# A change to a kernel

A Trainium2 kernel in raw Bass for eight cores. Each change is traced through the code before it is run; then its result is given, and at the end why.

## The inputs

From the reference program:

~~~python
kernel_name = 'mk_sandwich_d2_jaxref_r8_2bdd86'
~~~

The reference program's inputs, by name, type and shape, before any split over the cores:

~~~text
L0_attn_x: float32 [8, 512, 128]
L0_attn_Wq: float32 [128, 128]
L0_attn_gq: float32 [128]
L0_attn_bq: float32 [128]
L0_attn_Wk: float32 [128, 128]
L0_attn_gk: float32 [128]
L0_attn_bk: float32 [128]
L0_attn_Wv: float32 [128, 128]
L0_attn_gv: float32 [128]
L0_attn_bv: float32 [128]
L0_attn_Wp: float32 [128, 128]
L0_attn_bp: float32 [128]
L0_ffn_gate_w: float32 [16, 128]
L0_ffn_w1: float32 [16, 64, 128]
L0_ffn_w2: float32 [16, 128, 64]
L0_ffn_sfc1: float32 [256, 128]
L0_ffn_sfc2: float32 [256, 128]
L0_ffn_sfc3: float32 [128, 256]
L1_attn_W_Q: float32 [128, 128]
L1_attn_W_K: float32 [128, 128]
L1_attn_W_V: float32 [128, 128]
L1_attn_W_K_prime: float32 [128, 128]
L1_attn_W_O: float32 [128, 128]
L1_attn_alpha: float32 []
L1_ffn_wqkv: float32 [2, 128, 1536]
L1_ffn_q_scale: float32 [2, 64]
L1_ffn_k_scale: float32 [2, 64]
L1_ffn_wo: float32 [2, 512, 128]
L1_ffn_ln_g: float32 [2, 128]
L1_ffn_ln_b: float32 [2, 128]
L1_ffn_w1: float32 [2, 128, 682]
L1_ffn_b1: float32 [2, 682]
L1_ffn_w2: float32 [2, 341, 128]
L1_ffn_b2: float32 [2, 128]
~~~

## The kernel

This version passes the check below. Parts that the changes do not touch are left out, as marked.

~~~python
from contextlib import ExitStack
import numpy as np
import concourse.bass as bass
from concourse import mybir
ALU = mybir.AluOpType
ACT = mybir.ActivationFunctionType
AX = mybir.AxisListType
F32 = mybir.dt.float32
F32R = mybir.dt.float32r
BF16 = mybir.dt.bfloat16
U32 = mybir.dt.uint32
P = 128
B, N, D = 8, 512, 128
T = N // P
TILES = B * T
REST = TILES - T
CHUNKS = 4
CHUNK = REST // CHUNKS
EPS = 1e-5
NEG = -1e30
EXPERTS, HID_E, SHARED = 16, 64, 256
UNITS = SHARED // P + EXPERTS * HID_E // P
HEADS, HD = 16, 8
G = HEADS // 4
LAYERS, LH, LD = 2, 8, 64
INNER = LH * LD
PAIRS = LH // 2
BACK = 64
HID_F = 341
FF = [(0, 128), (128, 128), (256, HID_F - 256)]
def build(nc, x, wl0, gb, bp, gate, ew_a, ew_u, ew_d, wl1, alpha, wqkv, qks, wo, lngb, fw1, fb1, fw2, fb2,
          c_mat, c_sel, c_band, c_small, c_rot, c_place, out):
    ctx = ExitStack()
    with ctx:
        def sb(name, shape, dt=F32):
            return ctx.enter_context(nc.sbuf_tensor(name, shape, dt))
        def signal(name):
            return ctx.enter_context(nc.semaphore(name))
        ps = ctx.enter_context(nc.psum_tensor("ps", [P, 8, 512], F32))
        arena = ctx.enter_context(nc.sbuf_tensor("arena", [P, 8192], F32))
        arena2 = ctx.enter_context(nc.sbuf_tensor("arena2", [P, TILES * (D + 1)], F32))
        def part(start, *dims, arena=arena):
            names = "abcdef"[:len(dims)]
            size = int(np.prod(dims))
            flat = arena[:, start:start + size]
            if len(dims) == 1:
                return flat
            return flat.rearrange(f"p ({' '.join(names)}) -> p {' '.join(names)}", **dict(zip(names, dims)))
# ... lines 49 to 76 left out
        ident_r = sb("ident_r", [P, P], F32R)
# ... lines 78 to 129 left out
        q_max = sb("q_max", [P, G, N], F32R)
# ... lines 131 to 133 left out
        mx = sb("mx", [P, 2, T, P], F32R)
# ... lines 135 to 215 left out
        s_vps = signal("s_vps")
        s_vaug = signal("s_vaug")
        s_proj = signal("s_proj")
        s_ones = signal("s_ones")
# ... lines 220 to 224 left out
        s_aps = signal("s_aps")
        s_amax = signal("s_amax")
        s_mps = signal("s_mps")
        s_shift = signal("s_shift")
        s_sps = signal("s_sps")
        s_exp = signal("s_exp")
        s_pv = signal("s_pv")
        s_oT = signal("s_oT")
        s_ops = signal("s_ops")
        s_onrm = signal("s_onrm")
        s_att = signal("s_att")
        s_lout = signal("s_lout")
# ... lines 237 to 266 left out
        f_down = signal("f_down")
        s_final = signal("s_final")
        s_out = signal("s_out")
        out_rows = out.rearrange("(t p) d -> p t d", p=P)
        FIRST_LOADS = [(mats[:], c_mat), (w0[:], wl0)]
        LOADS = {
            "norm": [(gb_sb[:], gb), (bp_sb[:], bp)],
            "moe": [(gate_sb[:], gate), (sel_f, c_sel), (wa_sb[:], ew_a), (wu_sb[:], ew_u), (wd_sb[:], ew_d)],
            "staged": [(band_f, c_band), (rot_in, c_rot), (qks_sb[:], qks), (place_in, c_place),
                       (alpha_sb[:, 0:1], alpha)],
            "heads": [(w1_sb[:], wl1)],
            "local": [(wqkv_sb[:], wqkv), (wo_sb[:], wo),
                      (lngb_sb[:], lngb), (fw1_sb[:], fw1), (fb1_sb[:], fb1), (fw2_sb[:], fw2), (fb2_sb[:], fb2)],
        }
        FIRST_LOADED = 16 * len(FIRST_LOADS)
        LOADED = {use: 16 * len(loads) for use, loads in LOADS.items()}
        block = ctx.enter_context(nc.Block())
        STEPS = 2 * G
        STEP = 8
        EXP_AFTER = STEP + 2
        EXPS = STEP * STEPS
        BODIES = EXPS + EXP_AFTER + 6
        ALL_FIVE = -(-2 * (EXPS - EXP_AFTER) // 3) * 3
        def exp_bank(m):
            return m % 3 if m < ALL_FIVE else (m - ALL_FIVE) % 5
        KINDS = (1, 0, 2)
        TERMS = ((0, 0, 1), (0, 1, 0), (0, 1, 0))
        KIND_BANK = (0, 1, 1)
        SPREAD = 16 * 3
        TILE = 8
        AT = dict(project_k=-19, project_q=-16, project_v=-12, turn_k=-8, turn_q=-8, mask=-7, scores=-6, probs0=2,
                  probs1=4, weigh=7, output=8,
                  squares_k=-14, squares_q=-13, values=-2, copy_k=-5, copy_q=-4, exps0=-1, exps1=1, copy_probs0=6,
                  copy_probs1=6, heads=9,
                  rotate_k=-17, sums=-15, rotate_q=-14, scale_k=-13, max0=-6, max1=-2, sum0=-1, sum1=1, added=7,
                  norm_k=-15, rows_q=-14, norm_q=-12, norm0=-3, norm1=-2)
        HALF_AT = dict(turn_rows=(-20, -4), shift=(16, 43), turn_normed=(25, 51), up0=(26, 54), up1=(30, 56),
                       up2=(32, 57), down0=(36, 59), down1=(44, 63), down2=(45, 63),
                       copy_rows=(-21, 1), copy_normed=(27, 49), gelu0=(30, 57), gelu1=(39, 60), gelu2=(43, 62),
                       moments=(18, 36), normed=(20, 44), hid0=(26, 53), hid1=(28, 54), hid2=(35, 56),
                       bias=(34, 51), rows=(37, 62), last_moments=(52, 63), last_normed=(52, 66), last_added=(57, 79),
                       rstd=(18, 38), last_rstd=(61, 79))
        LAYER_SLOTS = 67
        FIRST, LAST = -21, 80
        H2 = N // 2
        sum_bank, up_bank = (0, 7), (1, 3)
        def timetable():
            return [(l, s - l * LAYER_SLOTS) for s in range(FIRST, (LAYERS - 1) * LAYER_SLOTS + LAST)
                    for l in range(LAYERS) if FIRST <= s - l * LAYER_SLOTS < LAST]
        def tile_at(n, op):
            t, r = divmod(n - AT[op], TILE)
            return t if r == 0 and 0 <= t < T else None
        def half_at(n, op):
            return HALF_AT[op].index(n) if n in HALF_AT[op] else None
        def half_no(l, t, e):
            return 2 * (l * T + t) + e + 1
        def half_norm_no(l, h):
            return 5 + 2 * l + h
        def last_norm_no(h):
            return 5 + 2 * LAYERS + h
        def turn_no(l, what, h):
            if what:
                return 5 + 4 * l + (2 if l + 1 < LAYERS else 1) * h
            return 3 + h if l == 0 else 2 + 4 * l + 2 * h
        def tiles_before(k):
            return T * (k - 1) if k <= 2 else 2 * T + 2 * (k - 3)
        def chunk_no(l, h, c):
            return 6 * l + 3 * h + c
        @block.sync
        def _(sp):
            def store_out():
                for h in range(2):
                    half = slice(2 * h, 2 * h + 2)
                    sp.wait_ge(s_final, h + 1)
                    sp.dma_start(out_rows[:, half, :], xc[:, half, :]).then_inc(s_out, 16)
            sp.dma_start(x_in[:, :, :], x[:, 0:T, :]).then_inc(p_own, 16)
            for c in range(CHUNKS):
# ... lines 344 to 348 left out
            def spread(g, kind):
                dst = q_max[:, g, :] if kind == 0 else kk[:, g, kind - 1, :]
                for r in range(3):
                    src = (near, left)[TERMS[kind][r]]
                    sp.dma_start(dst[r:P:4, :].bitcast(F32), src[32 * g:32 * g + 32, kind, :].bitcast(F32))\
                        .then_inc(s_spread[g][kind], 16)
# ... lines 355 to 370 left out
        def _(pool):
# ... lines 372 to 396 left out
            pool.wait_ge(s_disp, 1)
            pool.memset(mx[:, :, :, :].bitcast(F32), 0.0)
            pool.tensor_copy(ident_r[:, :], ident)
            pool.tensor_copy(place[:, :, :], place_in[:, :, :])
# ... lines 401 to 409 left out
            def rstd(k, m=T):
                dst = ln_rs2 if k in (2, 4) else ln_rs
                pool.wait_ge(s_var, k)
                pool.tensor_tensor(dst[:, 0:m], ln_ve[:, 0:m], half_neg[:, 0:m], ALU.pow).then_inc(s_rstd, 1)
# ... lines 414 to 419 left out
            rstd(2)
            pool.wait_ge(s_amax, 16)
            pool.tensor_copy(band[:, :, :], band_f[:, :, :])
            H = LD // 2
# ... lines 424 to 433 left out
            for g in range(G - 1):
                pool.wait_ge(s_onrm, 2 * g + 2)
                first, second = (o_nrm[:, i, :, :].rearrange("p (t j) d -> p t (j d)", t=T) for i in range(2))
                pool.tensor_tensor(att[:, :, 32 * g:32 * g + 32], first, second, ALU.add).then_inc(s_att, 1)
            rstd(3)
            rstd(4)
            def inverse_norms(l, t, c):
                pool.wait_ge(l_ss, l * T + t + 1)
                pool.tensor_tensor(rn[:, t, c, :], ssq[:, c, :], half_neg[:, 0:LH], ALU.pow)\
                    .then_inc((l_rnq, l_rnk)[c], 1)
            def q_rows(l, t):
                i = l * T + t + 1
                pool.wait_ge(l_qprod, i)
                if i >= 2:
                    pool.wait_ge(l_qps, i - 1)
                pool.tensor_tensor(qk_rows[:, 0, :], rq[:, 0, :], rq[:, 1, :], ALU.add).then_inc(l_qrow, 1)
            def norm_probs(l, t, e):
                pool.wait_ge(l_r, half_no(l, t, e))
                pool.tensor_tensor(l_p[:, e:LH:2, :], l_p[:, e:LH:2, :],
                                   l_rec[:, e:LH:2].unsqueeze(2).to_broadcast([P, PAIRS, P]), ALU.mult)\
                    .then_inc(l_pn, 1)
            for l, n in timetable():
# ... lines 456 to 473 left out
                h = half_at(n, "last_rstd")
                if h is not None and l == LAYERS - 1:
                    rstd(last_norm_no(h), 2)
        @block.scalar
        def _(act):
# ... lines 479 to 501 left out
            def columns(k, dst):
                act.wait_ge(s_turned, k)
                act.copy(dst, ps[:, 0, :]).then_inc(s_cols, 1)
# ... lines 505 to 518 left out
            def rounded(kind):
                act.wait_ge(s_proj, KINDS.index(kind) + 1)
                act.copy(near[:, kind, :], ps[:, KIND_BANK[kind], :]).then_inc(s_near, 1)
            def shifts(s):
                act.wait_ge(s_mps, s + 1)
                act.copy(q_exp[:, s % 2, :], ps[:, 7, :]).then_inc(s_shift, 1)
            def weighed(s):
                act.wait_ge(s_pv, 8 * (s + 1))
                if s >= 1:
                    act.wait_ge(s_ops, s)
                act.copy(oT[:, :], ps[:, 6, :]).then_inc(s_oT, 1)
            def exps(e, done=None):
                w, jp = divmod(e, 2)
                if jp == 0 and w >= 3:
                    act.wait_ge(s_pv, 2 * (w - 2))
                for i in range(2):
                    m = 2 * e + i
                    if i == 1 and done is not None:
                        weighed(done)
                    act.wait_ge(s_sps, m + 1)
                    act.activation(prob[:, w % 3, 2 * jp + i, :], ps[:, exp_bank(m), :], ACT.Exp,
                                   scale=HD ** -0.5).then_inc(s_exp, 1)
            def placed(i):
                act.wait_ge(s_placed, i + 1)
                dst = (kk[:, 0, 0, :], q_max[:, 0, :])[i]
                act.activation(dst, ps[:, (2, 6)[i], :], ACT.Identity, bias=(k_ones[:, 0:1], 0.0)[i]).then_inc(s_first, 1)
            rounded(KINDS[0])
            rounded(KINDS[1])
            act.wait_ge(s_ones, 1)
            placed(0)
            placed(1)
            rounded(KINDS[2])
            act.activation(scratch[:, :], zero, ACT.Exp)
            act.wait_ge(s_vone, 1)
            act.wait_ge(s_vps, 1)
            act.copy(v_aug[:, :, :, 0:HD], ps[:, 7, :].rearrange("p (t h d) -> p t h d", t=T, d=HD))\
                .then_inc(s_vaug, 1)
            for k in range(BODIES):
                e, s, r = k - EXP_AFTER, k // STEP - 1, k % STEP
                done = s - 1 if r == 4 and s >= 1 else None
                if 0 <= e < EXPS:
                    exps(e, done)
                elif done is not None:
                    weighed(done)
                if r == 0 and 0 <= s < STEPS:
                    shifts(s)
            columns(2, xT[:, :])
            act.wait_ge(s_zero, 1)
            act.wait_ge(s_w["local"], LOADED["local"])
            def columns_late(l, h):
                act.wait_ge(s_turned, turn_no(l, 0, h))
                act.copy(hT[0:64, H2 * h:H2 * h + H2], ps[0:64, sum_bank[h], H2:N])
                w = H2 - h
                act.copy(hT[64:P, H2 * h + 1:H2 * h + 1 + w], ps[64:P, sum_bank[h], H2:H2 + w])\
                    .then_inc(s_cols, 1)
            def normed_columns(l, h):
                act.wait_ge(s_turned, turn_no(l, 1, h))
                act.activation(xT[:, H2 * h:H2 * h + H2], ps[:, sum_bank[h], 0:H2], ACT.Identity,
                               bias=lngb_sb[:, l, 1:2], scale=lngb_sb[:, l, 0:1]).then_inc(s_cols, 1)
            def gelu(l, h, c):
                i, m = chunk_no(l, h, c), FF[c][1]
                act.wait_ge(f_up, i + 1)
                if i >= 2:
                    act.wait_ge(f_hid, i - 1)
                act.activation(act_h[0:m, i % 2, 0:H2], ps[0:m, up_bank[h] + c % 2, 0:H2], ACT.Gelu,
                               bias=fb1_sb[0:m, l, 1, c:c + 1]).then_inc(f_act, 1)
            def squares(l, t, c):
                i = l * T + t + 1
                if i >= 2:
                    act.wait_ge(l_ss, i - 1)
                act.wait_ge(l_qkv, 3 * (i - 1) + (2, 1)[c])
                act.activation(sq[:, c, :], ps[:, c, :], ACT.Square).then_inc(l_sq, 1)
            def values(l, t):
                i = l * T + t + 1
                act.wait_ge(l_qkv, 3 * i)
                act.copy(v_loc[:, t, :], ps[:, 2, :]).then_inc(l_v, 1)
            def turned_k(l, t):
                act.wait_ge(l_kps, l * T + t + 1)
                windows = kT[:, :, t * P:(t + 2) * P].rearrange("p a (b c) -> p a b c", c=64)
                act.copy(windows[:, :, 0:4:3, :], ps[:, 5, :].rearrange("p (a w c) -> p a w c", a=PAIRS, c=64))\
                    .then_inc(l_kT, 1)
            def turned_q(l, t):
                act.wait_ge(l_qps, l * T + t + 1)
                act.copy(qT[:, t % 2, :, :].rearrange("p a n -> p (a n)"), ps[:, 6, :]).then_inc(l_qT, 1)
            def turned_probs(l, t, e):
                act.wait_ge(l_pps, half_no(l, t, e))
                if t >= 1:
                    act.wait_ge(l_pv, l * T + t)
                act.copy(l_pT[:, e, :, :].rearrange("p a n -> p (a n)"), ps[:, 5 + e, :]).then_inc(l_pT_in, 1)
            def exps(l, t, e):
                act.wait_ge(l_max, half_no(l, t, e))
                if t >= 1:
                    act.wait_ge(l_pps, half_no(l, t - 1, e))
                for a in range(PAIRS):
                    h = 2 * a + e
                    last = act.activation(l_p[:, h, :], ps[:, 3 + e, a * P:(a + 1) * P], ACT.Exp,
                                          bias=l_nb[:, h:h + 1], scale=l_sc[:, t % 2, h:h + 1])
                last.then_inc(l_exp, 1)
            def heads_out(l, t):
                act.wait_ge(l_pv, l * T + t + 1)
                act.copy(l_oT[:, :, :].rearrange("p a n -> p (a n)"), ps[:, 7, :]).then_inc(l_o, 1)
            columns_late(0, 0)
            columns_late(0, 1)
            for l, n in timetable():
# ... lines 623 to 628 left out
                h = half_at(n, "copy_rows")
                if h is not None and l >= 1:
                    columns_late(l, h)
                t = tile_at(n, "copy_probs0")
# ... lines 633 to 660 left out
                for c in range(len(FF)):
                    h = half_at(n, f"gelu{c}")
                    if h is not None:
                        gelu(l, h, c)
                        if c == len(FF) - 1 and h == 1 and l + 1 < LAYERS:
                            act.activation(scratch[:, :], zero, ACT.Exp)
        @block.vector
        def _(dve):
            H = LD // 2
            def in_banks(first, second):
                return [ps[:, (first, second)[t // 2], t % 2 * P:(t % 2 + 1) * P] for t in range(T)]
            def moments(src, var, ready=None, count=0):
                for t in range(T):
                    if ready is not None and t % 2 == 0:
                        dve.wait_ge(ready, count + t // 2 + 1)
                    dve.bn_stats(ln_st[:, t, :], src[t])
                dve.drain()
                for t in range(T):
                    dve.bn_aggr(ln_mv[:, t, :], ln_st[:, t, :])
                dve.drain()
                dve.tensor_scalar(ln_ve[:, :], ln_mv[:, :, 1], EPS, None, ALU.add).then_inc(var, 1)
            def normed(src, dst, rows=None):
                for t in range(T):
                    tile = dve.tensor_scalar(dst[:, t, :], src[:, t, :], ln_mv[:, t, 0:1], ln_rs2[:, t:t + 1],
                                             ALU.subtract, ALU.mult)
                    if rows:
                        tile.then_inc(rows, 1)
                dve.drain()
            def residual_norm(k, src, ready, count, x_old, shifted, x_new, dst, var, rstd, rows):
                moments(src, var, ready, count)
                for t in range(T):
                    dve.scalar_tensor_tensor(shifted[:, t, :], src[t], ln_mv[:, t, 0:1], x_old[:, t, :],
                                             ALU.subtract, ALU.mult, accum_out=ln_cov[:, t:t + 1])
                dve.drain()
                dve.tensor_scalar(ln_cov[:, :], ln_cov[:, :], 2.0 / D, None, ALU.mult)
                dve.drain()
                dve.wait_ge(rstd, k)
                dve.scalar_tensor_tensor(ln_ve[:, :], ln_rs[:, :], -EPS, ln_cov[:, :], ALU.mult, ALU.add)
                dve.drain()
                dve.tensor_tensor(ln_ve[:, :], ln_ve[:, :], ln_rs[:, :], ALU.mult)
                dve.drain()
                dve.tensor_tensor(ln_ve[:, :], ln_ve[:, :], x_vk[:, :], ALU.add).then_inc(var, 1)
                for t in range(T):
                    dve.scalar_tensor_tensor(shifted[:, t, :], src[t], ln_rs[:, t:t + 1], x_old[:, t, :],
                                             ALU.mult, ALU.add)
                dve.tensor_tensor(ln_nm[:, :], ln_mv[:, :, 0], ln_rs[:, :], ALU.mult)
                dve.drain()
                dve.tensor_tensor(ln_mv[:, :, 0], ln_nm[:, :], x_mu[:, :], ALU.add)
                dve.drain()
                dve.wait_ge(rstd, k + 1)
                normed(shifted, dst, rows)
                for t in range(T):
                    dve.tensor_scalar(x_new[:, t, :], shifted[:, t, :], ln_nm[:, t:t + 1], None, ALU.subtract)
                dve.tensor_scalar(x_vk[:, :], ln_ve[:, :], 1.0, None, ALU.add)
                dve.drain()
# ... lines 716 to 720 left out
            def rest_stats(c):
                r = slice(c * CHUNK, (c + 1) * CHUNK)
                dve.wait_ge(p_rest[c], 16)
                for t in range(c * CHUNK, (c + 1) * CHUNK):
                    dve.bn_stats(r_st[:, t, :], x_rest[:, t, :])
                dve.drain()
                for t in range(c * CHUNK, (c + 1) * CHUNK):
                    dve.bn_aggr(r_mv[:, t, :], r_st[:, t, :])
                dve.drain()
                dve.tensor_scalar(r_ve[:, r], r_mv[:, r, 1], EPS, None, ALU.add).then_inc(p_var, 1)
# ... lines 731 to 764 left out
            def rows_ready(tiles):
                dve.drain().then_inc(s_rows, tiles)
# ... lines 767 to 784 left out
            def unit(n):
                dve.wait_ge(s_silu, n + 1)
                if n >= 2:
                    dve.wait_ge(s_down, n - 1)
                dve.tensor_tensor(hid[:, n % 2, :], ps[:, 3 + n % 2, :], act_h[:, n % 2, :], ALU.mult)\
                    .then_inc(s_hid, 1)
# ... lines 791 to 796 left out
            E = EXPERTS
# ... lines 798 to 809 left out
            def remainder(kind):
                dve.wait_ge(s_near, KINDS.index(kind) + 1)
                dve.tensor_tensor(left[:, kind, :], ps[:, KIND_BANK[kind], :], near[:, kind, :].bitcast(F32), ALU.subtract)\
                    .then_inc(s_left, 1)
            def maxima(n):
                s, qt, j = n // 16, n // 4 % 4, n % 4
                if s >= 2 and n % 16 == 0:
                    dve.wait_ge(s_mps, s - 1)
                dve.wait_ge(s_aps, n + 1)
                c = 32 * j + 3 + 4 * (s % 2)
                dve.tensor_reduce(mx[:, s % 2, qt, c:c + 1], ps[:, 3 + n % 3, :], AX.X, ALU.max,
                                  negate=True).then_inc(s_amax, 1)
            def output(s):
                g, a = divmod(s, 2)
                dve.wait_ge(s_ops, s + 1)
                if s >= 2 and a == 0:
                    dve.wait_ge(s_att, g)
                o = ps[:, 7, :].rearrange("p (u c) -> p u c", c=32)
                dve.reciprocal(rec[:, :], o[:, :, HD])
                dve.drain()
                dve.scalar_tensor_tensor(o_nrm[:, a, :, :], o[:, :, 0:HD], alpha_sb[:, a:a + 1],
                                         rec[:, :].unsqueeze(2).to_broadcast([P, T * 4, HD]), ALU.mult, ALU.mult)\
                    .then_inc(s_onrm, 1)
                if a == 1 and g == G - 1:
                    dve.drain()
                    first, second = (o_nrm[:, i, :, :].rearrange("p (t j) d -> p t (j d)", t=T) for i in range(2))
                    dve.tensor_tensor(att[:, :, 32 * g:32 * g + 32], first, second, ALU.add)
            dve.wait_ge(c_heads, 1)
            remainder(KINDS[0])
            remainder(KINDS[1])
            for k in range(BODIES):
                s, r = k // STEP - 1, k % STEP
                if k == 1:
                    remainder(KINDS[2])
                if k < EXPS:
                    maxima(2 * k)
                    maxima(2 * k + 1)
                if r == 7 and s >= 1:
                    output(s - 1)
            dve.wait_ge(s_att, G - 1)
            rows_ready(T)
            residual_norm(3, in_banks(1, 3), s_lout, 0, xb, o_rows, xc, y, s_var, s_rstd, s_rows)
            def half_moments(l, h):
                dve.wait_ge(l_shps, 2 * l + h + 1)
                for i in range(2):
                    dve.bn_stats(half_st[:, i, 0, :], rows_of[l][:, 2 * h + i, 0:64])
                    dve.bn_stats(half_st[:, i, 1, :], ps[:, up_bank[h], 64 * i:64 * i + 64])
                dve.drain()
                for i in range(2):
                    dve.bn_aggr(ln_mv[:, i, :], half_st[:, i, :, :].rearrange("p a s -> p (a s)"))
                dve.drain()
                dve.tensor_scalar(ln_ve[:, 0:2], ln_mv[:, 0:2, 1], EPS, None, ALU.add).then_inc(s_var, 1)
            def half_normed(l, h):
                dve.wait_ge(s_rstd, half_norm_no(l, h))
                for i in range(2):
                    for dst, src in ((xn[:, 2 * h + i, 0:64], rows_of[l][:, 2 * h + i, 0:64]),
                                     (xn[:, 2 * h + i, 64:P], ps[:, up_bank[h], 64 * i:64 * i + 64])):
                        last = dve.tensor_scalar(dst, src, ln_mv[:, i, 0:1], ln_rs[:, i:i + 1],
                                                 ALU.subtract, ALU.mult)
                    last.then_inc(s_rows, 1)
                dve.drain()
            def hidden(l, h, c):
                i, m = chunk_no(l, h, c), FF[c][1]
                dve.wait_ge(f_act, i + 1)
                if i >= 2:
                    dve.wait_ge(f_down, i - 1)
                dve.scalar_tensor_tensor(hid[0:m, i % 2, 0:H2], ps[0:m, up_bank[h] + c % 2, H2:N],
                                         fb1_sb[0:m, l, 0, c:c + 1], act_h[0:m, i % 2, 0:H2],
                                         ALU.add, ALU.mult).then_inc(f_hid, 1)
            def bias_added(l, h):
                src, dst = (v[:, 2 * h:2 * h + 2, :] for v in (rows_of[l], rows_of[l + 1]))
                dve.tensor_tensor(dst, src, fb2_sb[:, l, :].unsqueeze(1).to_broadcast([P, 2, D]), ALU.add)
            def ff_rows(l, h):
                dst = rows_of[l + 1][:, 2 * h:2 * h + 2, :]
                dve.drain()
                dve.wait_ge(f_down, chunk_no(l, h, 2) + 1)
                dve.tensor_tensor(dst, dst, ps[:, sum_bank[h], 0:H2].rearrange("p (t d) -> p t d", t=2), ALU.add)
                if l + 1 < LAYERS:
                    rows_ready(2)
                else:
                    dve.drain()
            def sums(l, t):
                i = l * T + t + 1
                dve.wait_ge(l_sq, 2 * i)
                if i >= 2:
                    dve.wait_ge(l_rnq, i - 1)
                dve.tensor_reduce(ssq[:, :, :], sq[:, :, :].rearrange("p i (h d) -> p i h d", d=LD), AX.X, ALU.add)
                dve.drain()
                dve.tensor_scalar(ssq[:, :, :], ssq[:, :, :], 1e-24, None, ALU.max).then_inc(l_ss, 1)
            def rotated(l, t, c):
                i = l * T + t + 1
                dve.wait_ge(l_sq, 2 * i - c)
                if i >= 2:
                    dve.wait_ge((l_qrow, l_krow)[c], i - 1)
                pa, pb = (rq[:, i, :].rearrange("p (h d) -> p h d", d=LD) for i in range(2)) if c == 0 else (ra, rb)
                src = ps[:, c, :].rearrange("p (h d) -> p h d", d=LD)
                cos = rot[:, l, 2 * c, t, :].unsqueeze(1).to_broadcast([P, LH, LD])
# ... lines 907 to 911 left out
                if c == 0:
                    last.then_inc(l_qprod, 1)
                else:
                    dve.drain()
                    dve.tensor_tensor(ra[:, :, :], ra[:, :, :], rb[:, :, :], ALU.add).then_inc(l_kread, 1)
            def scaled_k(l, t):
                i = l * T + t + 1
                dve.wait_ge(l_rnk, i)
                if i >= 2:
                    dve.wait_ge(l_kps, i - 1)
                dve.tensor_tensor(qk_rows[:, 1, :].rearrange("p (h d) -> p h d", d=LD), ra[:, :, :],
                                  rn[:, t, 1, :].unsqueeze(2).to_broadcast([P, LH, LD]), ALU.mult)\
                    .then_inc(l_krow, 1)
            def local_scale(l, t):
                dve.wait_ge(l_rnq, l * T + t + 1)
                dve.tensor_scalar(l_sc[:, t % 2, :], rn[:, t, 0, :], 8.0, None, ALU.mult)
            def local_max(l, t, e):
                r = slice(e, LH, 2)
                dve.wait_ge(l_s, half_no(l, t, e))
                dve.tensor_reduce(l_mx[:, r], ps[:, 3 + e, :].rearrange("p (a c) -> p a c", a=PAIRS), AX.X, ALU.max,
                                  negate=True)
                dve.drain()
                dve.tensor_tensor(l_nb[:, r], l_mx[:, r], l_sc[:, t % 2, r], ALU.mult).then_inc(l_max, 1)
            def reciprocals(l, t, e):
                r = slice(e, LH, 2)
                dve.wait_ge(l_exp, half_no(l, t, e))
                dve.tensor_reduce(l_sum[:, r], l_p[:, r, :], AX.X, ALU.add)
                dve.drain()
                dve.reciprocal(l_rec[:, r], l_sum[:, r]).then_inc(l_r, 1)
            def last_moments(h):
                for i in range(2):
                    dve.bn_stats(ln_st[:, i, :], y[:, 2 * h + i, :])
                dve.drain()
                for i in range(2):
                    dve.bn_aggr(ln_mv[:, i, :], ln_st[:, i, :])
                dve.drain()
                dve.tensor_scalar(ln_ve[:, 0:2], ln_mv[:, 0:2, 1], EPS, None, ALU.add).then_inc(s_var, 1)
            def last_normed(h):
                dve.wait_ge(s_rstd, last_norm_no(h))
                for i in range(2):
                    dve.tensor_scalar(xn[:, 2 * h + i, :], y[:, 2 * h + i, :], ln_mv[:, i, 0:1],
                                      ln_rs[:, i:i + 1], ALU.subtract, ALU.mult)
                dve.drain()
            def last_added(h):
                half = slice(2 * h, 2 * h + 2)
                dve.tensor_tensor(xc[:, half, :], xc[:, half, :], xn[:, half, :], ALU.add).then_inc(s_final, 1)
            def output_added(l, t):
                dve.wait_ge(l_wo, l * T + t + 1)
                dve.tensor_tensor(rows_of[l][:, t, :], rows_of[l][:, t, :], ps[:, 7, 0:D], ALU.add)\
                    .then_inc(l_res, 1)
# ... lines 962 to 1020 left out
        def _(pe):
            def turn(src, dst, rows=None, count=0):
                for t in range(T):
                    if rows:
                        pe.wait_ge(rows, count + (t + 1))
                    last = pe.transpose(dst[:, t * P:(t + 1) * P], src[:, t, :], ident)
                return last
            def stir(bank, times):
                for _ in range(times):
                    pe.matmul(ps[:, bank, :], calm[:, 0:P], calm[:, :], start=True, stop=True)
            pe.wait_ge(s_w0, FIRST_LOADED)
            pe.wait_ge(p_one, 1)
            def gram(i):
                last = pe.matmul(ps[:, 4, 0:D + 1], xn_all[:, i, 0:D], xn_all[:, i, :],
                                 start=(i == 0), stop=(i == TILES - 1))
                return last
# ... lines 1037 to 1048 left out
            last.then_inc(p_gram, 1)
            stir(0, 1)
            pe.wait_ge(p_cov, 1)
            for i in range(3):
                pe.matmul(ps[:, 6, i:i + 1], w0[:, i, :], cov[:, D:D + 1], start=True, stop=True)
            pe.matmul(ps[:, 5, 0:3 * D], cov[:, 0:D], w0[:, 0:3, :].rearrange("p i d -> p (i d)"),
                      start=True, stop=True).then_inc(p_wcov, 1)
            stir(0, 2)
            pe.wait_ge(p_prod, 1)
            for i in range(3):
                last = pe.matmul(ps[:, 7, i:i + 1], wcov[:, i, :], one, start=True, stop=True)
            last.then_inc(p_diag, 1)
            stir(0, 16)
            pe.wait_ge(s_sig, 1)
            for t in range(T):
                last = pe.transpose(ps[:, 3, t * P:(t + 1) * P], sig[:, 2, t * P:(t + 1) * P], ident)
            last.then_inc(a_turned, 1)
            stir(0, 3)
            pe.wait_ge(a_cols, 1)
            for t in range(T):
# ... lines 1069 to 1071 left out
            for bank in (3, 5):
                pe.matmul(ps[:, bank, 0:2 * P], ident, bp_sb[:, :].unsqueeze(1).to_broadcast([P, 2, D]),
                          start=True, stop=False, skip_group_check=True)
            pe.wait_ge(s_vv, 1)
            pe.matmul(ps[:, 4, P:2 * P], vv[:, :], w0[:, 3, :], start=True, stop=True).then_inc(s_vvwps, 1)
            stir(0, 1)
            pe.wait_ge(s_vvw, 1)
            pe.wait_ge(s_qk, 1)
            for t in range(T):
                last = pe.matmul(ps[:, (3, 5)[t // 2], t % 2 * P:(t % 2 + 1) * P], sig[:, 0, t * P:(t + 1) * P],
                                 vvw[:, :], start=False, stop=True, skip_group_check=True)
                if t % 2 == 1:
                    last.then_inc(s_oput, 1)
            def turn_rows(k, src):
                turn(src, ps[:, 0, :], s_rows, tiles_before(k)).then_inc(s_turned, 1)
            stir(0, 10)
            pe.wait_ge(a_var, 1)
            stir(0, 10)
            pe.wait_ge(a_var, 2)
            stir(0, 5)
            turn(xn, ps[:, 0, :], a_rows).then_inc(a_turned, 1)
            stir(7, 2)
            pe.wait_ge(a_cols, 2)
            pe.wait_ge(s_w["moe"], LOADED["moe"])
# ... lines 1096 to 1100 left out
            def down(n):
                pe.wait_ge(s_hid, n + 1)
                for t in range(T):
                    last = pe.matmul(ps[:, (7, 6)[t // 2], t % 2 * P:(t % 2 + 1) * P],
                                     hid[:, n % 2, t * P:(t + 1) * P], wd_sb[:, n, :],
                                     start=(n == 0 and t % 2 == 0), stop=(n == UNITS - 1), skip_group_check=True)
                    if t == T - 1 or n == UNITS - 1 and t % 2 == 1:
                        last.then_inc(s_down, 1)
            for n in range(UNITS):
# ... lines 1110 to 1118 left out
                if n < 2:
                    last = pe.matmul(ps[:, 3 + n % 2, :], wu_sb[:, n, :], xT[:, :], start=True, stop=True)
                else:
                    if n == 2:
                        pe.wait_ge(s_dispT, 1)
# ... lines 1124 to 1127 left out
            down(UNITS - 1)
            stir(0, 8)
            pe.wait_ge(s_var, 1)
            stir(0, 10)
            pe.wait_ge(s_var, 2)
            stir(0, 5)
            turn_rows(1, xn)
            stir(5, 3)
            pe.wait_ge(s_cols, 1)
            pe.wait_ge(c_heads, 1)
            pe.wait_ge(s_w["heads"], LOADED["heads"])
            def project_heads(kind):
                pe.matmul(ps[:, KIND_BANK[kind], :], w1_sb[:, kind, :], xT[:, :], start=True, stop=True).then_inc(s_proj, 1)
            def scores_for_maxima(n):
                s, qt, j = n // 16, n // 4 % 4, n % 4
                g, a = divmod(s, 2)
                r = slice(32 * j, 32 * j + 32)
                if n % 16 == 0:
                    if g == 0:
                        pe.wait_ge(s_first, 2)
                    else:
                        pe.wait_ge(s_spread[g][0], SPREAD)
                    if g or a:
                        pe.wait_ge(s_spread[g][1 + a], SPREAD)
                if n >= 3:
                    pe.wait_ge(s_amax, n - 2)
                pe.matmul(ps[:, 3 + n % 3, :], q_max[r, g, qt * P:(qt + 1) * P], kk[r, g, a, :],
                          start=True, stop=True).then_inc(s_aps, 1)
            def turn_maxima(s):
                g, a = divmod(s, 2)
                stir(7, 2)
                pe.matmul(ps[:, 7, :], ident_r[:, :], q_max[:, g, :], start=True, stop=False, skip_group_check=True)
                pe.wait_ge(s_amax, 16 * (s + 1))
                for qt in range(T):
                    last = pe.matmul(ps[:, 7, qt * P:(qt + 1) * P], mx[:, a, qt, :], ident_r[:, :],
                                     start=False, stop=True, skip_group_check=True)
                last.then_inc(s_mps, 1)
            def scores_for_exps(m):
                w, j = divmod(m, 4)
                s, kt = divmod(w, 4)
                g, a = divmod(s, 2)
                if m % 16 == 0:
                    pe.wait_ge(s_shift, s + 1)
                if 3 <= m < ALL_FIVE + 3:
                    pe.wait_ge(s_exp, m - 2)
                elif m >= ALL_FIVE + 5:
                    pe.wait_ge(s_exp, m - 4)
                r = slice(32 * j, 32 * j + 32)
                pe.matmul(ps[:, exp_bank(m), :], kk[r, g, a, kt * P:(kt + 1) * P], q_exp[r, a, :],
                          start=True, stop=True).then_inc(s_sps, 1)
            def weigh(w, h):
                s, kt = divmod(w, 4)
                half = slice(h * (N // 2), (h + 1) * (N // 2))
                pe.wait_ge(s_exp, 4 * w + 4)
                if kt == 0 and h == 0 and s >= 1:
                    pe.wait_ge(s_oT, s)
                for j in range(4):
                    last = pe.matmul(ps[32 * j:32 * j + 32, 6, half], v_aug[:, kt, 4 * (s // 2) + j, :],
                                     prob[:, w % 3, j, half], start=(kt == 0 and h == 0), stop=(kt == T - 1),
                                     skip_group_check=True)
                last.then_inc(s_pv, 1)
            def turn_output(s):
                pe.wait_ge(s_oT, s + 1)
                for t in range(T):
                    last = pe.transpose(ps[:, 7, t * P:(t + 1) * P], oT[:, t * P:(t + 1) * P], ident)
                last.then_inc(s_ops, 1)
            def project_values():
                for t in range(T):
                    last = pe.matmul(ps[:, 7, t * P:(t + 1) * P], xT[:, t * P:(t + 1) * P], w1_sb[:, 3, :],
                                     start=True, stop=True)
                last.then_inc(s_vps, 1)
            def place_first(i):
                kind, bank = KINDS[i], (2, 6)[i]
                pe.wait_ge(s_near, i + 1)
                pe.matmul(ps[:, bank, :], place[:, 2 * i, :], near[:, kind, :], start=True, stop=False)
                pe.wait_ge(s_left, i + 1)
                pe.matmul(ps[:, bank, :], place[:, 2 * i + 1, :], left[:, kind, :], start=False, stop=True)\
                    .then_inc(s_placed, 1)
            project_heads(KINDS[0])
            project_heads(KINDS[1])
            stir(6, 1)
            place_first(0)
            stir(6, 2)
            place_first(1)
            stir(7, 3)
            free = (s_vaug, 1)
            for k in range(BODIES):
                e, s, r = k - EXP_AFTER, k // STEP - 1, k % STEP
                for i in range(2):
                    if k < EXPS:
                        scores_for_maxima(2 * k + i)
                    if 0 <= e < EXPS:
                        scores_for_exps(2 * e + i)
                if k == 0:
                    project_heads(KINDS[2])
                if k == 1:
                    project_values()
                if e < 3:
                    stir(6, 3)
                if k > EXPS and e < EXPS:
                    stir(5, 2)
                if 3 <= e < EXPS + 3:
                    weigh((e - 3) // 2, (e - 3) % 2)
                if r == 0 and 0 <= s < STEPS:
                    pe.wait_ge(*free)
                    turn_maxima(s)
                    free = (s_shift, s + 1)
                if r == 7 and s >= 1:
                    pe.wait_ge(*free)
                    turn_output(s - 1)
                    free = (s_onrm, s)
            stir(2, 5)
            turn_rows(2, att)
            stir(2, 2)
            pe.wait_ge(s_cols, 2)
            for t in range(T):
                last = pe.matmul(ps[:, (1, 3)[t // 2], t % 2 * P:(t % 2 + 1) * P], xT[:, t * P:(t + 1) * P],
                                 w1_sb[:, 4, :], start=True, stop=True)
                if t % 2 == 1:
                    last.then_inc(s_lout, 1)
            stir(2, 6)
            pe.wait_ge(s_var, 3)
            stir(2, 10)
            pe.wait_ge(s_var, 4)
            stir(2, 5)
            def turn_half(l, what, h):
                k = turn_no(l, what, h)
                src = (rows_of[l], xn)[what]
                for i in range(2):
                    pe.wait_ge(s_rows, tiles_before(k) + i + 1)
                    o = H2 * (1 - what) + P * i
                    last = pe.transpose(ps[:, sum_bank[h], o:o + P], src[:, 2 * h + i, :], ident)
                last.then_inc(s_turned, 1)
            def project(l, t, c):
                i = l * T + t + 1
                if i >= 2:
                    pe.wait_ge((l_qprod, l_kread, l_v)[c], i - 1)
                pe.matmul(ps[:, c, :], hT[:, t * P:(t + 1) * P], wqkv_sb[:, l, c, :],
                          start=True, stop=True).then_inc(l_qkv, 1)
            def turn_q_or_k(l, t, c):
                i = l * T + t + 1
                rows, turned = ((l_qrow, l_qps), (l_krow, l_kps))[c]
                pe.wait_ge(rows, i)
                for a in range(PAIRS):
                    last = pe.transpose(ps[:, 6 - c, a * P:(a + 1) * P], qk_rows[:, c, a * P:(a + 1) * P], ident)
                last.then_inc(turned, 1)
            def local_masks(l, t):
                if l or t:
                    pe.wait_ge(l_exp, 2 * (l * T + t))
                if l and not t:
                    pe.wait_ge(f_hid, chunk_no(l - 1, 1, 2) + 1)
                masked = band[:, 0 if t else 1, :].unsqueeze(1).to_broadcast([P, PAIRS, P])
                for e in range(2):
                    pe.matmul(ps[:, 3 + e, :].rearrange("p (a c) -> p a c", a=PAIRS), ident_bf[:, :], masked,
                              start=True, stop=False, skip_group_check=True)
            def local_scores(l, t):
                pe.wait_ge(l_qT, l * T + t + 1)
                pe.wait_ge(l_kT, l * T + t + 1)
                windows = kT[:, :, t * P:(t + 2) * P].rearrange("p a (b c) -> p a b c", c=64)
                for a in range(PAIRS):
                    for w in range(2):
                        for e in range(2):
                            d, q = slice(64 * e, 64 * e + 64), slice(64 * w, 64 * w + 64)
                            last = pe.matmul(ps[q, 3 + e, a * P:(a + 1) * P].rearrange("p (b c) -> p b c", c=64),
                                             qT[d, t % 2, a, q], windows[d, a, 0:2, :] if w == 0 else windows[d, a, 0:4:3, :],
                                             start=False, stop=(a == PAIRS - 1), skip_group_check=True)
                            if a == PAIRS - 1 and w == 1:
                                last.then_inc(l_s, 1)
            def turn_probs(l, t, e):
                if t + 1 < T:
                    pe.wait_ge((l_kT, l_qT)[e], l * T + t + 2)
                if e == 0:
                    stir(5, 1)
                pe.wait_ge(l_pn, half_no(l, t, e))
                for a in range(PAIRS):
                    last = pe.transpose(ps[:, 5 + e, a * P:(a + 1) * P], l_p[:, 2 * a + e, :], ident)
                last.then_inc(l_pps, 1)
            def local_weigh(l, t):
                pe.wait_ge(l_pT_in, half_no(l, t, 1))
                pe.wait_ge(l_mix[t], 16 * (2 if t else 1) * (l + 1))
                if t >= 1:
                    pe.wait_ge(l_res, l * T + t)
                for a in range(PAIRS):
                    for w in range(2):
                        for e in range(2):
                            h, q = 2 * a + e, slice(64 * w, 64 * w + 64)
                            last = pe.matmul(ps[64 * e:64 * e + 64, 7, a * P + 64 * w:a * P + 64 * w + 64],
                                             (v_mix, v_loc)[w][:, t, h * LD:(h + 1) * LD], l_pT[:, e, a, q],
                                             start=(a == 0 and w == 0), stop=(a == PAIRS - 1 and w == 1),
                                             skip_group_check=True)
                last.then_inc(l_pv, 1)
            def output_rows(l, t):
                pe.wait_ge(l_o, l * T + t + 1)
                for a in range(PAIRS):
                    last = pe.matmul(ps[:, 7, 0:D], l_oT[:, a, :], wo_sb[:, l, a, :],
                                     start=(a == 0), stop=(a == PAIRS - 1))
                last.then_inc(l_wo, 1)
            def shift_upper(l, h):
                pe.wait_ge(l_res, l * T + 2 * h + 2)
                up, v = up_bank[h], rows_of[l]
                pe.matmul(ps[:, up, 0:P].rearrange("p (t d) -> p t d", t=2), shift, v[:, 2 * h:2 * h + 2, 64:P],
                          start=True, stop=False)
                if h == 0:
                    last = pe.matmul(ps[:, up, 64:P], carry, v[:, 0, 64:P], start=False, stop=True)
                else:
                    last = pe.matmul(ps[:, up, 0:P].rearrange("p (t d) -> p t d", t=2), carry, v[:, 1:3, 64:P],
                                     start=False, stop=True)
                last.then_inc(l_shps, 1)
            def ff_up(l, h, c):
                o, m = FF[c]
                if c == 0:
                    pe.wait_ge(s_cols, turn_no(l, 1, h))
                if c >= 2:
                    pe.wait_ge(f_hid, chunk_no(l, h, c) - 1)
                for a in range(2):
                    w = (1 - a) * HID_F + o
                    last = pe.matmul(ps[0:m, up_bank[h] + c % 2, H2 * a:H2 * a + H2], fw1_sb[:, l, w:w + m],
                                     xT[:, H2 * h:H2 * h + H2], start=True, stop=True)
                last.then_inc(f_up, 1)
            def ff_down(l, h, c):
                i, m = chunk_no(l, h, c), FF[c][1]
                pe.wait_ge(f_hid, i + 1)
                for t in range(2):
                    last = pe.matmul(ps[:, sum_bank[h], t * P:(t + 1) * P], hid[0:m, i % 2, t * P:(t + 1) * P],
                                     fw2_sb[0:m, l, c, :], start=(c == 0 and t == 0), stop=(c == 2),
                                     skip_group_check=True)
                last.then_inc(f_down, 1)
# ... lines 1355 to 1383 left out
                t = tile_at(n, "output")
# ... lines 1385 to 1420 left out
    half = np.arange(0, LD, 2, dtype=np.float32)
# ... lines 1422 to 1462 left out
def kernel(**inputs):
# ... lines 1464 to 1467 left out
    def cat(parts, axis=1):
        return np.concatenate(parts, axis=axis)
    def rows(v, shape):
        return np.broadcast_to(v, shape)
# ... lines 1472 to 1504 left out
    args = [nc.dram_tensor(k, a.shape, mybir.dt.from_np(a.dtype), kind="ExternalInput").ap()
            for k, a in cores[0].items()]
    args.append(nc.dram_tensor("out", (N, D), F32, kind="ExternalOutput").ap())
# ... lines 1508 to 1511 left out
~~~

## The check

Each version is built for the chip and then run in the instruction-level simulator with its race detector on. The run must end, and the outputs must be finite and agree with the reference within bounds. A version can fail by a data race, a semaphore race, a deadlock, NaN or inf, wrong values, a read of memory that it has not written, or a refusal by the build. The simulator fills memory that was never written with NaN and refuses most reads of bytes that still belong to an earlier tile. The race detector takes semaphore waits and drains, with what follows from them, as order. Queue order serves between TensorE's matmuls and transposes, except in the row-tile case below; on another engine it does not order a compute instruction's write after an earlier compute instruction's read, whatever the distance. It also counts as data races, when nothing orders them, two engines on one PSUM bank and 32-partition quadrant, reads included; two matmuls from different row tiles of one tiling mode into one bank and quadrant; and two Pool instructions in which different Q7 cores both read or both write the same 16 partitions, the cores being counted from each operand's start partition. A wait on an engine's compute instruction covers its earlier compute instructions. Most reads of SBUF or PSUM bytes last written under another tensor's name are refused, padding included.

## Change 1, to the kernel above

~~~diff
--- before.py
+++ after.py
@@ -285,7 +285,7 @@
         STEP = 8
         EXP_AFTER = STEP + 2
         EXPS = STEP * STEPS
-        BODIES = EXPS + EXP_AFTER + 6
+        BODIES = EXPS + EXP_AFTER + 11
         ALL_FIVE = -(-2 * (EXPS - EXP_AFTER) // 3) * 3
         def exp_bank(m):
             return m % 3 if m < ALL_FIVE else (m - ALL_FIVE) % 5
@@ -555,7 +555,7 @@
                 .then_inc(s_vaug, 1)
             for k in range(BODIES):
                 e, s, r = k - EXP_AFTER, k // STEP - 1, k % STEP
-                done = s - 1 if r == 4 and s >= 1 else None
+                done = s - 1 if r == 4 and 1 <= s <= STEPS else None
                 if 0 <= e < EXPS:
                     exps(e, done)
                 elif done is not None:
@@ -843,9 +843,10 @@
                     remainder(KINDS[2])
                 if k < EXPS:
                     maxima(2 * k)
+                if r == 4 and s >= 2:
+                    output(s - 2)
+                if k < EXPS:
                     maxima(2 * k + 1)
-                if r == 7 and s >= 1:
-                    output(s - 1)
             dve.wait_ge(s_att, G - 1)
             rows_ready(T)
             residual_norm(3, in_banks(1, 3), s_lout, 0, xb, o_rows, xc, y, s_var, s_rstd, s_rows)
@@ -1153,15 +1154,21 @@
                     pe.wait_ge(s_amax, n - 2)
                 pe.matmul(ps[:, 3 + n % 3, :], q_max[r, g, qt * P:(qt + 1) * P], kk[r, g, a, :],
                           start=True, stop=True).then_inc(s_aps, 1)
-            def turn_maxima(s):
-                g, a = divmod(s, 2)
-                stir(7, 2)
-                pe.matmul(ps[:, 7, :], ident_r[:, :], q_max[:, g, :], start=True, stop=False, skip_group_check=True)
-                pe.wait_ge(s_amax, 16 * (s + 1))
-                for qt in range(T):
-                    last = pe.matmul(ps[:, 7, qt * P:(qt + 1) * P], mx[:, a, qt, :], ident_r[:, :],
-                                     start=False, stop=True, skip_group_check=True)
-                last.then_inc(s_mps, 1)
+            def queries_put(s):
+                if s >= 3:
+                    pe.wait_ge(s_onrm, s - 2)
+                elif s >= 1:
+                    pe.wait_ge(s_shift, s)
+                else:
+                    pe.wait_ge(s_vaug, 1)
+                pe.matmul(ps[:, 7, :], ident_r[:, :], q_max[:, s // 2, :], start=True, stop=False,
+                          skip_group_check=True)
+            def turn_maxima(s, qt):
+                pe.wait_ge(s_amax, 16 * s + 4 * (qt + 1))
+                last = pe.matmul(ps[:, 7, qt * P:(qt + 1) * P], mx[:, s % 2, qt, :], ident_r[:, :],
+                                 start=False, stop=True, skip_group_check=True)
+                if qt == T - 1:
+                    last.then_inc(s_mps, 1)
             def scores_for_exps(m):
                 w, j = divmod(m, 4)
                 s, kt = divmod(w, 4)
@@ -1186,11 +1193,14 @@
                                      prob[:, w % 3, j, half], start=(kt == 0 and h == 0), stop=(kt == T - 1),
                                      skip_group_check=True)
                 last.then_inc(s_pv, 1)
-            def turn_output(s):
-                pe.wait_ge(s_oT, s + 1)
-                for t in range(T):
+            def turn_output(s, half):
+                if half == 0:
+                    pe.wait_ge(s_oT, s + 1)
+                    pe.wait_ge(s_shift, min(s + 3, STEPS))
+                for t in (2 * half, 2 * half + 1):
                     last = pe.transpose(ps[:, 7, t * P:(t + 1) * P], oT[:, t * P:(t + 1) * P], ident)
-                last.then_inc(s_ops, 1)
+                if half == 1:
+                    last.then_inc(s_ops, 1)
             def project_values():
                 for t in range(T):
                     last = pe.matmul(ps[:, 7, t * P:(t + 1) * P], xT[:, t * P:(t + 1) * P], w1_sb[:, 3, :],
@@ -1210,7 +1220,6 @@
             stir(6, 2)
             place_first(1)
             stir(7, 3)
-            free = (s_vaug, 1)
             for k in range(BODIES):
                 e, s, r = k - EXP_AFTER, k // STEP - 1, k % STEP
                 for i in range(2):
@@ -1228,14 +1237,15 @@
                     stir(5, 2)
                 if 3 <= e < EXPS + 3:
                     weigh((e - 3) // 2, (e - 3) % 2)
+                if r in (2, 3) and s >= 2:
+                    turn_output(s - 2, r - 2)
+                if r == 6 and s + 1 < STEPS:
+                    queries_put(s + 1)
+                if r == 7 and s + 1 < STEPS:
+                    for qt in range(T - 1):
+                        turn_maxima(s + 1, qt)
                 if r == 0 and 0 <= s < STEPS:
-                    pe.wait_ge(*free)
-                    turn_maxima(s)
-                    free = (s_shift, s + 1)
-                if r == 7 and s >= 1:
-                    pe.wait_ge(*free)
-                    turn_output(s - 1)
-                    free = (s_onrm, s)
+                    turn_maxima(s, T - 1)
             stir(2, 5)
             turn_rows(2, att)
             stir(2, 2)
~~~

### Trace

1. Hunks in diff order.
   - `BODIES` goes from 64 + 10 + 6 = 80 to 64 + 10 + 11 = 85. The loops on ScalarE, VectorE and TensorE gain trips 80 to 84.
   - ScalarE: `done` is limited to `1 <= s <= STEPS`. This touches `oT`, bank 6, `s_pv`, `s_ops`, `s_oT`.
   - VectorE: `output(s - 2)` runs at r = 4, between two `maxima`. This touches bank 7, `rec`, `o_nrm`, `s_onrm`, `s_att`.
   - TensorE: the old `turn_maxima` is split into `queries_put(s)` and `turn_maxima(s, qt)`, and the two `stir(7, 2)` are gone. This touches bank 7, `mx`, `s_amax`, `s_mps`.
   - `turn_output(s, half)` waits for `s_oT` and `s_shift`, and writes bank 7.
   - `free` is removed, and with it the waits on `(s_vaug, 1)`, `(s_shift, s + 1)` and `(s_onrm, s)`.
   - The TensorE loop gets a new placement.

2. Trip counts, with s = k // 8 - 1.
   - `queries_put(q)` runs at k = 8q + 6: q = 0 at 6, q = 7 at 62.
   - `turn_maxima(q, 0..2)` runs at 8q + 7, and `turn_maxima(q, 3)` at 8q + 8.
   - `turn_output(q)` runs at 8q + 26 and 8q + 27: q = 0 at 26/27, q = 7 at 82/83.
   - `output(q)` runs at 8q + 28: the last at 84, the last trip of 85.
   - `weighed(q)` runs at 8q + 20: the last at 76. At k = 84, s = 9, so `done` is None. Eight of each; the counts agree.

3. Are the partial waits on `s_amax` enough for `mx`? `maxima(n)` has `s, qt, j = n // 16, n // 4 % 4, n % 4`, so the four columns of block qt in step s are finished at 16s + 4(qt + 1). That is exactly the new wait. Reuse of an `mx` half is held by `dve.wait_ge(s_mps, s - 1)`, and the increment stays on qt = 3, the last reader. Closed.

4. Does `queries_put` read `q_max` too soon? Step q's first score matmul, at k = 8q, already waited for `s_first` 2 or `s_spread[g][0]`; `queries_put(q)` follows on the same queue at 8q + 6. `ident_r` is copied by Pool before `place`, which `place_first` reads before the loop after `pe.wait_ge(c_heads, 1)`. The increment of `c_heads` is in left-out lines, but no new access to it precedes the `place` read. Closed as far as printed.

5. Does the accumulation in bank 7 survive between k = 8q + 6 and 8q + 8? The Trainium skill's PSUM page says a `first_mm` matmul clears the bank's bits on its quadrants. In those three trips TensorE's other outputs are banks 0 to 5 and bank 6; `turn_output` comes at r = 2, 3, and `project_values` at k = 1. Nothing cuts the group. Closed.

6. Could the new waits form a cycle?
   - k = 26: `turn_output(0, 0)` waits for `s_oT` 1 (ScalarE, k = 20) and `s_shift` 3 (`shifts(2)`, k = 24), which needs `s_mps` 3 from TensorE at k = 24. All are earlier.
   - k = 28: `output(0)` waits for `s_ops` 1 (TensorE, k = 27); TensorE's scores at 28 need only `s_amax` 54 and 55, from before it. ScalarE's `weighed(1)` also needs only `s_ops` 1.
   - k = 30: `queries_put(3)` waits for `s_onrm` 1, from k = 28.
   - k = 76: `weighed(7)` needs `s_ops` 7, from k = 75, and `s_pv` 64, from that trip's last `weigh`.
   - k = 84: `output(7)` needs `s_ops` 8, from k = 83. No cycle.

7. Bank 7, who frees it before each write: first and middle trips.
   - `queries_put(0)`: `s_vaug` 1 covers ScalarE's read of the values.
   - `queries_put(1)` and `(2)`: `s_shift` 1 and 2 cover the previous shift read.
   - `turn_output(0, 0)` at k = 26: `s_shift` 3 covers `shifts(2)`.
   - `queries_put(3)` at k = 30: `s_onrm` 1 covers `output(0)`.
   - `turn_output(1, 0)` at k = 34: `s_shift` 4 covers `shifts(3)`; `output(0)` is covered by the k = 30 wait.
   - `queries_put(7)` at k = 62: `s_onrm` 5 covers `output(4)`. `turn_output(5, 0)` at k = 66: `s_shift` 8 covers `shifts(7)`.
   So far each `output` read is released by the next `queries_put`.

8. Last trips: what holds `turn_output(6, 0)`, k = 74, behind `output(5)`, which reads bank 7 at VectorE's k = 68? There is no `queries_put(8)`, because `s + 1 < STEPS` fails at k = 70. The printed waits are `pe.wait_ge(s_oT, 7)` and `pe.wait_ge(s_shift, min(9, 8))`, that is 8. `s_shift` 8 is ScalarE at k = 64, before `output(5)` has its data at all. `s_oT` 7 comes from `weighed(6)`, which waits for `s_pv` 56 and `s_ops` 6. `s_ops` 6 is the end of `turn_output(5)`, the producer that `output(5)` itself waits for, and not the end of the read.

9. Is there a path through some other semaphore? From k = 66 to 74 TensorE waits on `s_exp` in `scores_for_exps` and `weigh`, and on `s_oT`. ScalarE's exps wait on `s_sps` and `s_pv`, both TensorE's. `scores_for_maxima` stops at k = 63, so `s_amax` carries nothing after `output(4)`. `s_onrm` 6 is awaited only by Pool, whose `s_att` goes to VectorE. No edge leads from `output(5)` to TensorE before k = 74.

10. The accesses conflict. `pe.transpose(ps[:, 7, t * P:(t + 1) * P], ...)` writes all 128 partitions of bank 7, while `dve.reciprocal(rec[:, :], o[:, :, HD])` and the `scalar_tensor_tensor` read the same bytes. The PSUM page also names two engines on one bank and quadrant as a collision. Several trips lie between them, but distance is not order. The removed `free = (s_onrm, s)` supplied it. `turn_output(7, 0)` at k = 82 against `output(6)` has the same gap: `s_oT` 8 needs `s_pv` 64 and `s_ops` 7.

11. Remaining places. `oT` is rewritten after `s_ops` s, now on half 1, the last transpose: closed. `o_nrm` reuse keeps `s_att` g: closed. `q_exp` half s % 2 is rewritten after `s_mps` s + 1, behind all step s - 2 scores on TensorE's queue: closed. `turn_rows(2, att)` waits for `s_rows`, after `output(7)`: closed.

12. Weighing. Steps 3 to 7 give correct values and no cycle, and no new operand is of a new kind. Steps 8 to 10 leave two write-after-read pairs on bank 7 unordered on every schedule, first `output(5)` against `turn_output(6, 0)`. The forecast is a data race in PSUM at the tail of the loop.

Verdict before the run: it fails with a data race (chance of passing: 5 in 100).

### Result

The version failed with a data race.

~~~text
PsumBankConflict: PSUM bank conflict (core 0): PE WRITE(ps) and the earlier DVE READ(ps) both use PSUM bank 7, partitions 0-31, and nothing orders them: the earlier instruction is DVE instruction #330 and engine PE is only synchronized with DVE instructions through #328.
Prior Instruction I-1622 : DVE TensorScalarPtr out=[dt.float32@o_nrm_set+128:[[256, 128], [1, 128]]] in=[dt.float32@ps_set+3584:[[4096, 128], [32, 16], [1, 8]], dt.float32@alpha_sb_set+1:[[2, 128], [1, 1]], dt.float32@rec_set:[[16, 128], [1, 16], [0, 8]]] op0=AluOpType.mult reverse0=False op1=AluOpType.mult reverse1=False apply_transpose=False is_tensor_scalar_addr=False is_scalar_tensor_tensor=True is_tensor_tensor_scan=False negate_second_output=False  update:S[s_onrm]++1
Current Instruction I-3482 :  PE Matmult wait:S[s_shift]>=8 out=[dt.float32@ps_set+3584:[[4096, 128], [1, 128]]] in=[dt.float32@mats_set:[[512, 128], [1, 128]], dt.float32@oT_set:[[512, 128], [1, 128]]] start_tensor_calc=True stop_tensor_calc=True is_transpose=True tile_size=(128, 128) tile_position=(0, 0) 
~~~

## Trying a fix

Steps 8 to 10 found this. I-3482, waiting on `s_shift` 8, opens `turn_output(6, 0)`. I-1622, with offsets `+1` and `+128`, is `output(5)`, DVE #330; #328 is the last of 128 maxima. Both `turn_output(6, 0)` and `turn_output(7, 0)` need `s_onrm` s.

~~~diff
--- before.py
+++ after.py
@@ -1198,4 +1198,6 @@
                     pe.wait_ge(s_oT, s + 1)
                     pe.wait_ge(s_shift, min(s + 3, STEPS))
+                    if s >= 1:
+                        pe.wait_ge(s_onrm, s)
                 for t in (2 * half, 2 * half + 1):
                     last = pe.transpose(ps[:, 7, t * P:(t + 1) * P], oT[:, t * P:(t + 1) * P], ident)
~~~

`s_onrm` s ends `output(s - 1)`, which runs at k = 8s + 20, before the wait at 8s + 26; it needs only `s_ops` s, so no cycle appears. Up to s = 5 the wait repeats what `queries_put` ensured. At 6 and 7 it orders bank 7 and, through `s_ops`, the next rewrite of `rec` after its last read. No count changes. What remains is a hidden fault in left-out lines, a small risk. Chance of passing: 93 in 100.

The patched version passed the check.

The pass confirms `s_onrm` s at `turn_output(s, 0)`, though not on a chip. It cures the fault: TensorE's tail transposes give up running ahead of VectorE's previous read, and the interleaving stays. The run did not separate the waits for s 1 to 5, which are redundant. "it needs only `s_ops` s" is false: `output(2)`, `output(4)` and `output(6)` also wait for `s_att`. Tying #328 to the last maximum is likely, since numbering includes left-out lines. No other place needs mending.

## Why change 1 failed

The check requires order between two engines on one PSUM bank and quadrant. Before the change, `free = (s_onrm, s)` with `pe.wait_ge(*free)` supplied it through the tail. The Trainium skill's PSUM page says that such a collision is not arbitrated and returns wrong data, and a transpose that overtakes the read overwrites its input. A chip run could go wrong if VectorE lags; the trips between make it timing-dependent (not run).

The trace in hindsight. Steps 8 to 10 decided it and named the reported pair.

Step 9 has one false clause: "`s_amax` carries nothing after `output(4)`". `output(4)` runs at k = 60, after `maxima(120)`; `maxima(121)` to `maxima(127)` follow, and TensorE waits for `s_amax` 128 in `turn_maxima(7, 3)` at k = 64. That still precedes `output(5)`, so the finding stands.

Smaller slips change nothing in the finding. Step 1 speaks of "the two `stir(7, 2)`", but the diff removes one such line, a call that issues two matmuls. Step 6 says that `weighed(1)` needs only `s_ops` 1, but it also waits for `s_pv` 16, from `weigh(7, 1)` at k = 28, which needs `s_exp` 32 from k = 25. It also says that TensorE's scores at 28 need only `s_amax` 54 and 55; those for the exps wait for `s_exp` 34 and 35, reached by k = 27. There is still no cycle.

Step 11 leaves out `rec`. The wait of `output(6)` for `s_att` 3 ordered it after `output(5)`, but nothing ordered the rewrite in `output(7)` after the last read of `rec` in `output(6)`, since `s_ops` 8 did not follow `s_onrm` 7. The new wait supplies that too.

Step 4 rested partly on left-out lines for `c_heads`. The second gap named in step 10, `output(6)` against `turn_output(7, 0)`, was not reported separately; the patched version closes it with `s_onrm` 7. Its pass also supports the counts and absence of a cycle in steps 2 and 6, in the simulator.

To carry over. When a wait that frees a PSUM bank is moved into another step that reuses the bank, run the last trips by hand: where that step no longer runs, each remaining writer must still be ordered after the previous reader, by a wait of its own or by an order that follows from other waits.
